# A change to a kernel

A Trainium2 kernel in Tile for eight cores. Each change is traced through the code before it is run; then its result is given, and at the end why.

## The inputs

From the reference program:

~~~python
kernel_name = 'mk_metaformer_d1_conv_nchw128_r4_de9199'
_drawn_inputs = setup_float32
def setup_float32(seed: int=0):
    np.random.seed(seed)
    _w = jnp.asarray
    def _rec_inputs():
        import jax
        import jax.numpy as jnp
        _gk = jax.random.key(0)
        x = -7.109e-05 + 0.9999 * jax.random.normal(jax.random.fold_in(_gk, 1), (8, 32, 64, 64), jnp.float32)
        return x
    x = _rec_inputs()
    def _L0_conv_setup():
        import jax, jax.numpy as jnp
        import numpy as np
        HEADS = 4
        DIM_HEAD = 32
        LN_EPS = 1e-05
        key = jax.random.key(0)
        k1, k2, k3 = jax.random.split(key, 3)
        B, C, T, F = (8, 32, 64, 64)
        hidden = HEADS * DIM_HEAD
        x = jax.random.normal(k1, (B, C, T, F), dtype=jnp.float32)
        w_qkv = jax.random.normal(k2, (hidden * 3, C), dtype=jnp.float32) * (1.0 / np.sqrt(C))
        b_qkv = jnp.zeros((hidden * 3,), dtype=jnp.float32)
        w_out = jax.random.normal(k3, (C, hidden), dtype=jnp.float32) * (1.0 / np.sqrt(hidden))
        b_out = jnp.zeros((C,), dtype=jnp.float32)
        g_ln = jnp.ones((C,), dtype=jnp.float32)
        return {'x': x, 'w_qkv': w_qkv, 'b_qkv': b_qkv, 'w_out': w_out, 'b_out': b_out, 'g_ln': g_ln}
    _L0_conv_all = _L0_conv_setup()
    _L0_conv_in = {k: v for k, v in _L0_conv_all.items() if k in ('w_qkv', 'b_qkv', 'w_out', 'b_out', 'g_ln')}
    del _L0_conv_all
    def _L0_ffn_setup():
        import jax, jax.numpy as jnp
        import numpy as np
        B, N, D, C, E, K = (8, 2048, 32, 32, 8, 2)
        key = jax.random.key(0)
        k0, k1, k2 = jax.random.split(key, 3)
        x = jax.random.normal(k0, (B, N, D), dtype=jnp.float32)
        router_w = jax.random.normal(k1, (D, E), dtype=jnp.float32) * 0.05
        router_b = jnp.zeros((E,), dtype=jnp.float32)
        expert_w = jax.random.normal(k2, (E, D, C), dtype=jnp.float32) * (1.0 / np.sqrt(D))
        expert_b = jnp.zeros((E, C), dtype=jnp.float32)
        return {'x': x, 'router_w': router_w, 'router_b': router_b, 'expert_w': expert_w, 'expert_b': expert_b}
    _L0_ffn_all = _L0_ffn_setup()
    _L0_ffn_in = {k: v for k, v in _L0_ffn_all.items() if k in ('router_w', 'router_b', 'expert_w', 'expert_b')}
    del _L0_ffn_all
    return {'x': x, 'L0_conv_w_qkv': _L0_conv_in['w_qkv'], 'L0_conv_b_qkv': _L0_conv_in['b_qkv'], 'L0_conv_w_out': _L0_conv_in['w_out'], 'L0_conv_b_out': _L0_conv_in['b_out'], 'L0_conv_g_ln': _L0_conv_in['g_ln'], 'L0_ffn_router_w': _L0_ffn_in['router_w'], 'L0_ffn_router_b': _L0_ffn_in['router_b'], 'L0_ffn_expert_w': _L0_ffn_in['expert_w'], 'L0_ffn_expert_b': _L0_ffn_in['expert_b']}
def setup_float32(seed=0):
    import zlib
    import numpy as np
    out = dict(_drawn_inputs(seed))
    spreads = {'L0_conv_b_qkv': (0.0, 2.0),
     'L0_conv_b_out': (0.0, 0.1),
     'L0_conv_g_ln': (1.0, 0.2),
     'L0_ffn_router_b': (0.0, 0.1),
     'L0_ffn_expert_b': (0.0, 0.1)}
    factors = {'L0_conv_w_qkv': 8.0, 'L0_conv_w_out': 8.0}
    for name, (base, spread) in spreads.items():
        noise = np.random.default_rng([zlib.crc32(name.encode()), seed]).standard_normal(out[name].shape)
        drawn = base * np.exp(spread * noise) if base else spread * noise
        out[name] = jnp.asarray(drawn.astype(out[name].dtype))
    for name, factor in factors.items():
        out[name] = (out[name] * factor).astype(out[name].dtype)
    return out
def setup_inputs():
    return {k: jnp.asarray(v).astype(jnp.bfloat16) for k, v in setup_float32(0).items()}
~~~

## The kernel

This version passes the check below.

~~~python
import numpy as np
import ml_dtypes
import concourse.bass as bass
from concourse import mybir
from concourse.libnrt import logical_to_physical_core_id, PhysicalAddress
from concourse.replica_groups import get_dma_mask_from_physical
F32 = mybir.dt.float32
F32R = mybir.dt.float32r
BF = mybir.dt.bfloat16
I32 = mybir.dt.int32
ACT = mybir.ActivationFunctionType
ALU = mybir.AluOpType
AX = mybir.AxisListType
ENG = mybir.EngineType
LN_EXP_SET = 6
NORM2_LIMIT = 160.0
def input_shard_spec():
    return {"x": (("core_a", "core_b", "hbm"), None, None, None)}
def kernel(tc, ins, outs):
    nc = tc.nc
    x_d = ins["x"]
    wqkv, bqkv = ins["L0_conv_w_qkv"], ins["L0_conv_b_qkv"]
    wout, bout, gln = ins["L0_conv_w_out"], ins["L0_conv_b_out"], ins["L0_conv_g_ln"]
    rw, rb = ins["L0_ffn_router_w"], ins["L0_ffn_router_b"]
    ew, eb = ins["L0_ffn_expert_w"], ins["L0_ffn_expert_b"]
    out = outs[0]
    p = np.arange(128)
    eye = np.eye(128)
    bdg = (p[:, None] // 32 == p[None, :] // 32).astype(np.float64)
    cen = eye - bdg / 32.0
    gm = (p[:, None] // 32 == np.arange(4)[None, :]).astype(np.float64)
    z = np.zeros((128, 44))
    for i in range(44):
        if i % 16 >= 12:
            z[:, i] = gm[:, i % 16 - 12]
    last = (p % 32 == 31).astype(np.float64)[:, None]
    sel = np.zeros((128, 4, 128))
    for t in range(4):
        for g in range(4):
            sel[32 * g + 4 * t + p // 32, t, p] = 1.0
    coef = np.ones((128, 2, 33))
    coef[:, 0, 32], coef[:, 1, 32] = 6.0 / 38.4, 0.0
    perm = ((p[:, None] % 32) * 4 + p[:, None] // 32 == p[None, :]).astype(np.float64)
    egm = (p[:, None] // 8 == np.arange(4)[None, :]).astype(np.float64)
    consts = np.concatenate([cen, bdg / 32.0, eye, gm, z, last, coef.reshape(128, 66), egm, perm], axis=1)
    NCB = consts.shape[1]
    cb_d = nc.inline_tensor(consts.astype(ml_dtypes.bfloat16), name="cst_b")
    se_d = nc.inline_tensor(sel.reshape(128, 512).astype(ml_dtypes.bfloat16), name="cst_e")
    with tc.sbuf_pool(name="per", bufs=1) as P, tc.sbuf_pool(name="wk", bufs=3) as W, \
            tc.psum_pool(name="pa", bufs=2) as PA, tc.psum_pool(name="pb", bufs=3) as PB, \
            tc.psum_pool(name="pc", bufs=1) as PC:
        nc.scalar.add_instruction(mybir.InstLoadActFuncSet(
            name=nc.get_next_instruction_name(), act_func_set_id=LN_EXP_SET, ins=[], outs=[]))
        wz = P.tile([128, 512], BF, name="wz")
        nc.vector.memset(wz[:], 0.0)
        xv = x_d[:, :, :, :].rearrange("b c (g t) f -> (b g) c (t f)", g=4)
        x = P.tile([128, 1024], BF, name="x")
        cb = P.tile([128, NCB], BF, name="cb")
        nc.sync.dma_start(out=x[:, 0:512], in_=xv[:, :, 0:512])
        nc.scalar.dma_start(out=cb[:], in_=cb_d[:, :])
        wb3 = P.tile([128, 3, 33], BF, name="wb3")
        nc.sync.dma_start(out=x[:, 512:1024], in_=xv[:, :, 512:1024])
        nc.scalar.dma_start(out=wb3[:, :, 0:32], in_=wqkv[:, :].rearrange("(s p) c -> p s c", s=3))
        nc.sync.dma_start(out=wb3[:, :, 32:33], in_=bqkv[:].rearrange("(s p) -> p s", s=3).unsqueeze(2))
        won = P.tile([32, 128], BF, name="won")
        nc.sync.dma_start(out=won[:], in_=wout[:, :])
        sel = P.tile([128, 4, 128], BF, name="sel")
        nc.sync.dma_start(out=sel[:].rearrange("p a b -> p (a b)"), in_=se_d[:, :])
        cenb, bdgb, ident = (cb[:, 128 * i:128 * i + 128] for i in range(3))
        gmb, zb, lastb = cb[:, 384:388], cb[:, 388:432], cb[:, 432:433]
        coef = cb[:, 433:499].rearrange("p (s c) -> p s c", s=2)
        egmb, permb = cb[0:32, 499:503], cb[:, 503:631]
        bog = P.tile([128, 2], BF, name="bog")
        nc.sync.dma_start(out=bog[:, 0:1], in_=bout[:].unsqueeze(0).unsqueeze(2).to_broadcast([4, 32, 1]))
        nc.sync.dma_start(out=bog[:, 1:2], in_=gln[:].unsqueeze(0).unsqueeze(2).to_broadcast([4, 32, 1]))
        rwr = P.tile([128, 8], BF, name="rwr")
        nc.sync.dma_start(out=rwr[:], in_=rw[:, :].unsqueeze(0).to_broadcast([4, 32, 8]))
        rbt = P.tile([128, 8], BF, name="rbt")
        nc.sync.dma_start(out=rbt[:], in_=rb[:].unsqueeze(0).to_broadcast([128, 8]))
        ebr = P.tile([32, 32], BF, name="ebr")
        nc.sync.dma_start(out=ebr[:], in_=eb[:, :].unsqueeze(0).to_broadcast([4, 8, 32]))
        ewr = P.tile([128, 8, 32], BF, name="ewr")
        for g in range(4):
            nc.gpsimd.dma_start(out=ewr[32 * g:32 * g + 32, :, :], in_=ew[:, :, :].rearrange("e d c -> d e c"))
        eps1 = P.tile([128, 1], F32, name="eps1")
        nc.vector.memset(eps1[:], 1e-6)
        eps2 = P.tile([128, 1], F32, name="eps2")
        nc.vector.memset(eps2[:], 1e-5)
        onec = P.tile([128, 1], BF, name="onec")
        nc.vector.memset(onec[:], 1.0)
        xt = P.tile([128, 32, 32], BF, name="xt")
        nc.gpsimd.memset(xt[:, :, 31:32], 1.0)
        order = tc.manual_schedule(engines={ENG.PE, ENG.Activation, ENG.DVE})
        order.__enter__()
        def warm(wd, n):
            for _ in range(n):
                nc.tensor.matmul(wd, wz[:, 0:128], wz[:, 0:wd.shape[-1]], start=True, stop=True)
        wd = PC.tile([128, 512], F32, name="pt")
        warm(wd[:], 5)
        xl = P.tile([128, 1024], BF, name="xl")
        wT = P.tile([128, 2, 128], BF, name="wT")
        wr = P.tile([128, 2, 4, 32], BF, name="wr")
        halves = [slice(0, 512), slice(512, 1024)]
        parts = [slice(0, 256), slice(256, 512), slice(512, 1024)]
        sq = P.tile([128, 1024], BF, name="sq")
        xcs = [PB.tile([128, 512], F32, name="b") for _ in range(3)]
        vas = [PA.tile([128, 512], F32, name="a") for _ in range(2)]
        lns = [P.tile([128, q.stop - q.start], F32, name="ln1%d" % q.start) for q in parts]
        rss = [P.tile([128, q.stop - q.start], F32, name="rs1%d" % q.start) for q in parts]
        def ln_1(i):
            nc.scalar.activation(lns[i][:], vas[i][:, 0:parts[i].stop - parts[i].start], ACT.Ln, bias=eps1[:, 0:1])
        def exp_1(i):
            nc.scalar.activation(rss[i][:], lns[i][:], ACT.Exp, scale=-0.5)
        def mul_1(i):
            nc.vector.tensor_tensor(xl[:, parts[i]], xcs[i][:, 0:parts[i].stop - parts[i].start], rss[i][:], ALU.mult)
        for i in range(2):
            nc.tensor.matmul(xcs[i][:, 0:256], cenb, x[:, parts[i]], start=True, stop=True)
            nc.scalar.activation(sq[:, parts[i]], xcs[i][:, 0:256], ACT.Square)
        nc.tensor.matmul(xcs[2][:], cenb, x[:, parts[2]], start=True, stop=True)
        for i in range(2):
            nc.tensor.matmul(vas[i][:, 0:256], bdgb, sq[:, parts[i]], start=True, stop=True)
        ln_1(0)
        ln_1(1)
        exp_1(0)
        exp_1(1)
        nc.vector.tensor_copy(wr[:], wb3[:, 0:2, 0:32].unsqueeze(2).to_broadcast([128, 2, 4, 32]))
        tp = PC.tile([128, 288], BF, name="pt")
        wtp = tp[:, 256:288]
        for i in range(2):
            nc.tensor.transpose(tp[:, 128 * i:128 * i + 128], wr[:, i].rearrange("p g c -> p (g c)"), ident)
        xcb = P.tile([128, 512], BF, name="xcb")
        nc.vector.tensor_copy(xcb[:], xcs[2][:])
        nc.vector.tensor_tensor(sq[:, parts[2]], xcb[:], xcb[:], ALU.mult)
        vas.append(PA.tile([128, 512], F32, name="a"))
        nc.tensor.transpose(wtp, won[:], ident[0:32, 0:32])
        nc.tensor.matmul(vas[2][:], bdgb, sq[:, parts[2]], start=True, stop=True)
        ln_1(2)
        exp_1(2)
        mul_1(0)
        nc.vector.tensor_copy(wT[:].rearrange("p a b -> p (a b)"), tp[:, 0:256])
        mul_1(1)
        bqf = P.tile([128, 1], F32, name="bqf")
        nc.vector.tensor_copy(bqf[:], wb3[:, 0, 32:33])
        wqT, wkT = wT[:, 0, :], wT[:, 1, :]
        bocg = P.tile([128, 1], F32, name="bocg")
        boc = bocg[:, 0:1]
        glf = P.tile([128, 1], F32, name="glf")
        wvr = P.tile([128, 4, 32], BF, name="wvr")
        gx = P.tile([128, 4, 33], BF, name="gx")
        nc.gpsimd.tensor_copy(gx[:, :, 32:33], lastb.unsqueeze(1).to_broadcast([128, 4, 1]))
        nc.gpsimd.tensor_tensor(wvr[:, :, 0:31], wb3[:, 2, 0:31].unsqueeze(1).to_broadcast([128, 4, 31]),
                                wb3[:, 2, 31:32].unsqueeze(1).to_broadcast([128, 4, 31]), ALU.subtract)
        nc.gpsimd.tensor_copy(wvr[:, :, 31:32], wb3[:, 2, 32:33].unsqueeze(1).to_broadcast([128, 4, 1]))
        nc.gpsimd.tensor_copy(glf[:], bog[:, 1:2])
        rww = P.tile([128, 288], BF, name="rww")
        nc.gpsimd.tensor_tensor(rww[:, 0:32].rearrange("p (g e) -> p g e", g=4), rwr[:].unsqueeze(1).to_broadcast([128, 4, 8]),
                                gmb.unsqueeze(2).to_broadcast([128, 4, 8]), ALU.mult)
        nc.gpsimd.tensor_copy(rww[:, 32:288].rearrange("p (o e) -> p o e", e=8), ewr[:].rearrange("p e o -> p o e"))
        cgr = P.tile([128, 128], F32R, name="cgr")
        nc.gpsimd.tensor_scalar(cgr[:], cenb, glf[:, 0:1], None, ALU.mult)
        gmn = P.tile([128, 4], BF, name="gmn")
        nc.gpsimd.tensor_scalar(gmn[:], gmb, 1.0 / 32.0, None, ALU.mult)
        dgr = P.tile([128, 128], F32R, name="dgr")
        nc.gpsimd.tensor_scalar(dgr[:], permb, glf[:, 0:1], None, ALU.mult)
        ebd = P.tile([32, 32, 4], BF, name="ebd")
        nc.gpsimd.tensor_tensor(ebd[:], ebr[:].unsqueeze(2).to_broadcast([32, 32, 4]),
                                egmb.unsqueeze(1).to_broadcast([32, 32, 4]), ALU.mult)
        cwx = P.tile([128, 288], BF, name="cwx")
        cwl = P.tile([128, 32], BF, name="cwl")
        cwt = P.tile([128, 288], F32R, name="cwt")
        qe = P.tile([128, 4, 1024], BF, name="qe")
        qn = P.tile([128, 4, 1024], BF, name="qn")
        pts = P.tile([128, 128], BF, name="pts")
        wos = P.tile([128, 1], F32, name="wos")
        woc = P.tile([128, 32], F32, name="woc")
        wom = P.tile([128, 4, 32], BF, name="wom")
        rk = P.tile([128, 1], F32, name="rk")
        mo = P.tile([128, 32], BF, name="mo")
        def grp(g):
            return slice(32 * g, 32 * g + 32)
        def q_exp(h, g2):
            s = halves[h]
            qc = PA.tile([128, 2, 512], F32, name="a")
            for i in range(2):
                g = 2 * g2 + i
                nc.tensor.matmul(qc[:, i, :], wqT[grp(g), :], xl[grp(g), s], start=True, stop=True)
            nc.scalar.activation(qe[:, 2 * g2:2 * g2 + 2, s], qc[:], ACT.Exp, bias=bqf[:, 0:1])
        def q_sums(h):
            sp = (PC.tile([128, 128], F32, name="pt") if h else PB.tile([128, 128], F32, name="b"))
            for t in range(4):
                for g in range(4):
                    nc.tensor.matmul(sp[grp(g), :], zb[:, 12 - 4 * t:44 - 4 * t],
                                     qe[:, g, 512 * h + 128 * t:512 * h + 128 * t + 128], start=t == 0, stop=t == 3)
            return sp
        def q_ln(sp):
            lq = W.tile([128, 128], F32, name="lq")
            nc.scalar.activation(lq[:], sp[:], ACT.Ln)
            return lq
        def q_recip(lq):
            rq = W.tile([128, 128], BF, name="rq")
            nc.scalar.activation(rq[:], lq[:], ACT.Exp, scale=-1.0)
            return rq
        def q_spread(g2, rq):
            rp = PA.tile([128, 2, 512], F32, name="a")
            for t in range(4):
                for i in range(2):
                    g = 2 * g2 + i
                    nc.tensor.matmul(rp[:, i, 128 * t:128 * t + 128], sel[grp(g), t, :], rq[grp(g), :], start=True, stop=True)
            return rp
        def q_spread1(g2, rq):
            rp = [PB.tile([128, 512], F32, name="b") for _ in range(2)]
            for t in range(4):
                for i in range(2):
                    g = 2 * g2 + i
                    nc.tensor.matmul(rp[i][:, 128 * t:128 * t + 128], sel[grp(g), t, :], rq[grp(g), :], start=True, stop=True)
            return rp
        def q_norm1(h, g, rp):
            nc.vector.tensor_tensor(qn[:, g, halves[h]], rp[:], qe[:, g, halves[h]], ALU.mult)
        def q_norm(h, g, rp):
            nc.vector.tensor_tensor(qn[:, g, halves[h]], rp[:, g % 2, :], qe[:, g, halves[h]], ALU.mult)
        def k_exp(hh, g2):
            kp = PA.tile([128, 2, 4, 128], F32, name="a")
            for t in range(4):
                b = 128 * (4 * hh + t)
                for i in range(2):
                    g = 2 * g2 + i
                    nc.tensor.matmul(kp[:, i, t, :], xl[grp(g), b:b + 128], wkT[grp(g), :], start=True, stop=True)
            ke = W.tile([128, 2, 4, 128], BF, name="ke")
            nc.scalar.activation(ke[:], kp[:], ACT.Exp)
            return ke
        def k_sums(pt, hh, g2, ke):
            for t in range(4):
                for i in range(2):
                    j = (2 * t + i) % 4
                    first = hh == 0 and g2 == 0 and t < 2
                    end = hh == 1 and g2 == 1 and t >= 2
                    nc.tensor.matmul(pt[grp(j), 0:128], xt[:, 16 * hh + 4 * t + 2 * g2 + i, :], ke[:, i, t, :], start=first, stop=end)
        wsq = P.tile([128, 2, 33], BF, name="wsq")
        wsf = P.tile([128, 2, 33], F32, name="wsf")
        wn2 = P.tile([128, 2], F32, name="wn2")
        bad = P.tile([128, 2], BF, name="bad")
        flag = P.tile([1, 1], I32, name="flag")
        def bound():
            nc.vector.tensor_tensor(wsq[:], wb3[:, 0:2, :], coef, ALU.mult)
            nc.vector.tensor_tensor(wsf[:], wsq[:], wb3[:, 0:2, :], ALU.mult)
            nc.vector.reduce_sum(wn2[:], wsf[:], AX.X)
            nc.vector.tensor_scalar(bad[:], wn2[:], NORM2_LIMIT, None, ALU.is_ge)
        def bound_pe():
            bdp = PB.tile([1, 1], F32, name="b")
            nc.tensor.matmul(bdp[:], onec[:], bad[:, 0:1], start=True, stop=False)
            nc.tensor.matmul(bdp[:], onec[:], bad[:, 1:2], start=False, stop=True)
            nc.vector.tensor_scalar(flag[:], bdp[:], 0.0, None, ALU.is_gt)
        def shifted_attention():
            wbd = P.tile([128, 2, 4, 128], BF, name="wbd")
            for i in range(2):
                nc.vector.tensor_tensor(wbd[:, i], wT[:, i].unsqueeze(1).to_broadcast([128, 4, 128]),
                                        gmb.unsqueeze(2).to_broadcast([128, 4, 128]), ALU.mult)
            wqb, wkb = (wbd[:, i].rearrange("p g m -> p (g m)") for i in range(2))
            ones = P.tile([128, 128], BF, name="ones")
            nc.vector.memset(ones[:], 1.0)
            mk8 = P.tile([128, 8], F32, name="mk8")
            for g in range(4):
                for h in range(2):
                    kc = PB.tile([128, 512], F32, name="b")
                    nc.tensor.matmul(kc[:], wbd[:, 1, g, :], xl[:, halves[h]], start=True, stop=True)
                    nc.vector.reduce_max(mk8[:, 2 * g + h:2 * g + h + 1], kc[:], AX.X)
            mk = P.tile([128, 1], BF, name="mk")
            nc.vector.reduce_max(mk[:], mk8[:], AX.X)
            mkp = PB.tile([1, 128], F32, name="b")
            nc.tensor.matmul(mkp[:], mk[:], ident, start=True, stop=True)
            nmk = P.tile([128, 128], BF, name="nmk")
            nc.vector.memset(nmk[:], 0.0)
            nc.vector.tensor_scalar(nmk[0:1, :], mkp[:], -1.0, None, ALU.mult)
            bqp = PB.tile([1, 128], BF, name="b")
            nc.tensor.transpose(bqp[:], wb3[:, 0, 32:33], ident)
            bqr = P.tile([128, 128], BF, name="bqr")
            nc.vector.memset(bqr[:], 0.0)
            nc.vector.tensor_copy(bqr[0:1, :], bqp[:])
            mq = P.tile([128, 8, 16], BF, name="mq")
            nmq = P.tile([128, 1024], BF, name="nmq")
            nc.vector.memset(nmq[:], 0.0)
            for t in range(8):
                qp = PB.tile([128, 512], F32, name="b")
                nc.tensor.matmul(qp[:], ones[:], bqr[:].unsqueeze(1).to_broadcast([128, 4, 128]), start=True, stop=False)
                nc.tensor.matmul(qp[:], xl[:, 128 * t:128 * t + 128], wqb, start=False, stop=True)
                nc.vector.reduce_max(mq[:, t, :], qp[:].rearrange("p (a d) -> p a d", d=32), AX.X)
            for h in range(2):
                mqp = PB.tile([16, 512], BF, name="b")
                for t in range(4):
                    nc.tensor.transpose(mqp[:, 128 * t:128 * t + 128], mq[:, 4 * h + t, :], ident)
                nc.vector.tensor_scalar(nmq[0:16, halves[h]], mqp[:], -1.0, None, ALU.mult)
            for h in range(2):
                for g in range(4):
                    qc = PB.tile([128, 512], F32, name="b")
                    nc.tensor.matmul(qc[:], sel[:, g, :], nmq[:, halves[h]], start=True, stop=False)
                    nc.tensor.matmul(qc[:], wbd[:, 0, g, :], xl[:, halves[h]], start=False, stop=True)
                    nc.scalar.activation(qe[:, g, halves[h]], qc[:], ACT.Exp, bias=bqf[:, 0:1])
            sp = PB.tile([128, 512], F32, name="b")
            for g in range(4):
                nc.tensor.matmul(sp[grp(g), :], zb[:, 12:44], qe[:, g, halves[0]], start=True, stop=True)
            rf = P.tile([128, 512], F32, name="rf")
            nc.vector.tensor_scalar(rf[:], sp[:], 0.5, None, ALU.max)
            nc.scalar.activation(rf[:], rf[:], ACT.Ln)
            rq = P.tile([128, 512], BF, name="rq5")
            nc.scalar.activation(rq[:], rf[:], ACT.Exp, scale=-1.0)
            for g in range(4):
                rp = PB.tile([128, 512], F32, name="b")
                nc.tensor.matmul(rp[:], sel[grp(g), 0, :], rq[grp(g), :], start=True, stop=True)
                nc.vector.tensor_tensor(qn[:, g, halves[0]], rp[:], qe[:, g, halves[0]], ALU.mult)
            pp = PC.tile([128, 512], F32, name="pt")
            for t in range(8):
                kp = PB.tile([128, 512], F32, name="b")
                nc.tensor.matmul(kp[:], ones[:], nmk[:].unsqueeze(1).to_broadcast([128, 4, 128]), start=True, stop=False)
                nc.tensor.matmul(kp[:], xl[:, 128 * t:128 * t + 128], wkb, start=False, stop=True)
                ke = W.tile([128, 512], BF, name="kes")
                nc.scalar.activation(ke[:], kp[:], ACT.Exp)
                nc.tensor.matmul(pp[:], xt[:, 4 * t:4 * t + 4, :].rearrange("p g c -> p (g c)"), ke[:], start=t == 0, stop=t == 7)
            for j in range(4):
                nc.vector.tensor_copy(pts[grp(j), :], pp[grp(j), 128 * j:128 * j + 128])
        def m_chain():
            mp = PB.tile([128, 33], F32, name="b")
            for h in range(4):
                nc.tensor.matmul(mp[grp(h), :], pts[:, grp(h)], gx[:, h, :], start=True, stop=True)
            nc.vector.reciprocal(rk[:], mp[:, 32:33])
            nc.vector.tensor_scalar(mo[:], mp[:, 0:32], rk[:, 0:1], None, ALU.mult)
        def forms():
            gxp = PB.tile([128, 128], F32, name="b")
            nc.tensor.matmul(gxp[:], wvr[:].rearrange("p j c -> p (j c)"), wom[:].rearrange("p h c -> p (h c)"), start=True, stop=True)
            nc.vector.tensor_copy(gx[:, :, 0:32], gxp[:].rearrange("p (h c) -> p h c", h=4))
            cwp = PB.tile([128, 288], F32, name="b")
            nc.tensor.matmul(cwp[:], cenb, rww[:], start=True, stop=True)
            nc.vector.tensor_copy(cwx[:], cwp[:])
            nc.vector.tensor_tensor(cwl[:], cwp[:, 0:32], cwx[:, 0:32], ALU.subtract)
            nc.vector.tensor_scalar(cwt[:], cwp[:], glf[:, 0:1], None, ALU.mult)
            bp = PB.tile([128, 1], F32, name="b")
            nc.tensor.matmul(bp[:], cenb, bog[:, 0:1], start=True, stop=True)
            nc.vector.tensor_copy(bocg[:, 0:1], bp[:])
        def attention():
            ke00 = k_exp(0, 0)
            forms()
            ke01 = k_exp(0, 1)
            sp = q_sums(0)
            lq = q_ln(sp)
            rq = q_recip(lq)
            pt = PC.tile([128, 512], F32, name="pt")
            ke10 = k_exp(1, 0)
            k_sums(pt, 0, 0, ke00)
            ke11 = k_exp(1, 1)
            ra, rb = q_spread1(0, rq)
            k_sums(pt, 0, 1, ke01)
            q_norm1(0, 0, ra)
            q_exp(1, 0)
            q_norm1(0, 1, rb)
            ra, rb = q_spread1(1, rq)
            k_sums(pt, 1, 0, ke10)
            q_norm1(0, 2, ra)
            q_exp(1, 1)
            k_sums(pt, 1, 1, ke11)
            nc.vector.tensor_copy(pts[:], pt[:, 0:128])
            q_norm1(0, 3, rb)
            m_chain()
        bound()
        q_exp(0, 0)
        nc.vector.reduce_sum(wos[:], wtp, AX.X)
        nc.vector.tensor_scalar(wos[:], wos[:], -1.0 / 32.0, None, ALU.mult)
        nc.vector.tensor_scalar(woc[:], wtp, wos[:, 0:1], 32.0 ** -0.5 / 4096.0, ALU.add, ALU.mult)
        nc.vector.tensor_tensor(wom[:], woc[:].unsqueeze(1).to_broadcast([128, 4, 32]),
                                gmb.unsqueeze(2).to_broadcast([128, 4, 32]), ALU.mult)
        bound_pe()
        mul_1(2)
        q_exp(0, 1)
        xtp = PC.tile([128, 32, 32], BF, name="pt")
        for t in range(4):
            nc.tensor.transpose(xtp[:, 4 * t:4 * t + 4, :].rearrange("p g c -> p (g c)"), xl[:, 128 * t:128 * t + 128], ident)
        nc.vector.tensor_copy(xt[:, 0:16, 0:31], xtp[:, 0:16, 0:31])
        for t in range(4, 8):
            nc.tensor.transpose(xtp[:, 4 * t:4 * t + 4, :].rearrange("p g c -> p (g c)"), xl[:, 128 * t:128 * t + 128], ident)
        need = nc.values_load(flag[0:1, 0:1], engines=(ENG.PE, ENG.Activation, ENG.DVE), min_val=0, max_val=1)
        nc.vector.tensor_copy(xt[:, 16:32, 0:31], xtp[:, 16:32, 0:31])
        with tc.If(need, preferred_fallthrough_block=False) as cmp:
            shifted_attention()
            forms()
            m_chain()
        with cmp.Else():
            attention()
        tmp = P.tile([128, 1024], F32R, name="tmp")
        gT = P.tile([32, 1024], BF, name="gT")
        ys = P.tile([128, 8, 1024], BF, name="ys")
        zt = P.tile([128, 8, 1024], BF, name="zt")
        G = [128, 4, 4, 8]
        class Half:
            def __init__(self, h, eng):
                self.h, self.s, self.eng = h, halves[h], eng
            def proj(self):
                self.op = PB.tile([128, 512], F32, name="b")
                for g in range(4):
                    nc.tensor.matmul(self.op[grp(g), :], mo[:], qn[:, g, self.s], start=True, stop=True)
            def square2(self):
                self.sq2 = W.tile([128, 512], BF, name="sq2")
                nc.scalar.activation(self.sq2[:], self.op[:], ACT.Square, bias=boc)
            def var2(self):
                self.va = PB.tile([128, 512], F32, name="b")
                nc.tensor.matmul(self.va[:], bdgb, self.sq2[:], start=True, stop=True)
            def ln2(self):
                self.ln = W.tile([128, 512], F32, name="ln512")
                nc.scalar.activation(self.ln[:], self.va[:], ACT.Ln, bias=eps2[:, 0:1])
            def exp2(self):
                self.rs = W.tile([128, 512], F32, name="rs512")
                nc.scalar.activation(self.rs[:], self.ln[:], ACT.Exp, scale=-0.5)
            def norm2(self):
                nc.vector.scalar_tensor_tensor(tmp[:, self.s], self.op[:], boc, self.rs[:], ALU.add, ALU.mult)
            def center(self):
                self.tc = PB.tile([128, 512], F32, name="b")
                nc.tensor.matmul(self.tc[:], cenb, x[:, self.s], start=True, stop=False)
            def center_tmp(self):
                nc.tensor.matmul(self.tc[:], cgr[:], tmp[:, self.s], start=False, stop=True)
            def square3(self):
                self.sq3 = W.tile([128, 512], BF, name="sq3")
                nc.scalar.activation(self.sq3[:], self.tc[:], ACT.Square)
            def logits(self):
                self.lv = PC.tile([128, 4, 36], F32, name="pt")
                for t in range(4):
                    c = slice(512 * self.h + 128 * t, 512 * self.h + 128 * t + 128)
                    nc.tensor.matmul(self.lv[:, t, 0:32], x[:, c], cwx[:, 0:32], start=True, stop=False)
                    nc.tensor.matmul(self.lv[:, t, 0:32], x[:, c], cwl[:], start=False, stop=False)
                    nc.tensor.matmul(self.lv[:, t, 0:32], tmp[:, c], cwt[:, 0:32], start=False, stop=True)
            def var3(self):
                for t in range(4):
                    nc.tensor.matmul(self.lv[:, t, 32:36], self.sq3[:, 128 * t:128 * t + 128], gmn[:], start=True, stop=True)
            def dev3(self):
                l3 = W.tile([128, 4, 4], F32, name="l3")
                nc.scalar.activation(l3[:], self.lv[:, :, 32:36], ACT.Ln, bias=eps2[:, 0:1])
                self.r3 = W.tile([128, 4, 4], F32, name="r3")
                nc.scalar.activation(self.r3[:], l3[:], ACT.Exp, scale=-0.5)
            def experts(self, u):
                y = [PA.tile([128, 2, 2, 256], F32, name="a") for _ in range(2)]
                for k in range(2):
                    for g in range(4):
                        b = 512 * self.h + 128 * (2 * u + k)
                        nc.tensor.matmul(y[g // 2][:, g % 2, k, :], x[grp(g), b:b + 128], cwx[grp(g), 32:288], start=True, stop=False)
                    for g in range(4):
                        b = 512 * self.h + 128 * (2 * u + k)
                        nc.tensor.matmul(y[g // 2][:, g % 2, k, :], tmp[grp(g), b:b + 128], cwt[grp(g), 32:288], start=False, stop=True)
                return y
            def copy(self, u, g2, y):
                k = 4 * self.h + 2 * u
                nc.scalar.copy(ys[:, k:k + 2].rearrange("p t (g c) -> p g t c", g=4)[:, 2 * g2:2 * g2 + 2], y[:])
            def scores(self):
                lr = W.tile(G, F32, name="lr")
                nc.vector.tensor_tensor(lr[:], self.lv[:, :, 0:32].rearrange("p t (g e) -> p t g e", e=8),
                                        self.r3[:].unsqueeze(3).to_broadcast(G), ALU.mult)
                self.lg = W.tile(G, F32, name="lg")
                nc.vector.tensor_tensor(self.lg[:], lr[:], rbt[:].unsqueeze(1).unsqueeze(2).to_broadcast(G), ALU.add)
            def tops(self):
                self.mx = W.tile([128, 4, 4, 8], F32, name="mx")
                for t in range(4):
                    for g in range(4):
                        nc.vector.max(self.mx[:, t, g, :], self.lg[:, t, g, :])
            def shifted(self):
                m1, m2 = self.mx[:, :, :, 0:1], self.mx[:, :, :, 1:2]
                self.dd = W.tile([128, 4, 4, 9], F32, name="dd")
                nc.vector.tensor_tensor(self.dd[:, :, :, 8:9], m2, m1, ALU.subtract)
                nc.vector.tensor_tensor(self.dd[:, :, :, 0:8], self.lg[:], m1.to_broadcast(G), ALU.subtract)
                self.k2 = W.tile(G, F32, name="k2")
                nc.vector.tensor_tensor(self.k2[:], self.lg[:], m2.to_broadcast(G), ALU.is_ge)
            def exps(self):
                self.ex = W.tile([128, 4, 4, 9], F32, name="ex")
                nc.scalar.activation(self.ex[:], self.dd[:], ACT.Exp)
            def gates(self):
                dn = W.tile([128, 4, 4], F32, name="dn")
                nc.vector.tensor_scalar(dn[:], self.ex[:, :, :, 8], 1.0, None, ALU.add)
                em = W.tile(G, F32, name="em")
                self.eng.tensor_tensor(em[:], self.ex[:, :, :, 0:8], self.k2[:], ALU.mult)
                nc.vector.reciprocal(dn[:], dn[:])
                dr = W.tile([128, 4, 4], F32, name="dr")
                nc.vector.tensor_tensor(dr[:], dn[:], self.r3[:], ALU.mult)
                self.gr = W.tile(G, BF, name="gr")
                nc.vector.tensor_tensor(self.gr[:], em[:], dr[:].unsqueeze(3).to_broadcast(G), ALU.mult)
                self.gt = W.tile(G, BF, name="gt")
                self.eng.tensor_tensor(self.gt[:], em[:], dn[:].unsqueeze(3).to_broadcast(G), ALU.mult)
            def times(self, t, eng):
                k = 4 * self.h + t
                eng.tensor_tensor(zt[:, k, :].rearrange("p (o g e) -> p g o e", g=4, e=8),
                                  ys[:, k, :].rearrange("p (g o e) -> p g o e", g=4, e=8),
                                  self.gr[:, t].unsqueeze(2).to_broadcast([128, 4, 32, 8]), ALU.mult)
            def turn_pe(self):
                self.gtp = PC.tile([32, 512], BF, name="pt")
                for t in range(4):
                    nc.tensor.transpose(self.gtp[:, 128 * t:128 * t + 128], self.gt[:, t].rearrange("p g e -> p (g e)"), ident)
            def turn_copy(self):
                nc.scalar.copy(gT[:, self.s], self.gtp[:])
        class Chunk:
            def __init__(self, s):
                self.s, self.w = s, s.stop - s.start
            def residual(self):
                self.fp = PB.tile([128, self.w], F32, name="b")
                nc.tensor.matmul(self.fp[:], permb, x[:, self.s], start=True, stop=False)
                nc.tensor.matmul(self.fp[:], dgr[:], tmp[:, self.s], start=False, stop=False)
            def bias(self, last=False):
                nc.tensor.matmul(self.fp[:], ebd[:].rearrange("p c g -> p (c g)"), gT[:, self.s], start=False, stop=last)
            def add(self, i, last=False):
                k = self.s.start // 128 + i
                for e in range(8):
                    nc.tensor.matmul(self.fp[:, 128 * i:128 * i + 128], zt[:, k, :].rearrange("p (m e) -> p m e", e=8)[:, :, e],
                                     ident, start=False, stop=last and e == 7)
            def finish(self):
                f = own[:, self.s]
                nc.scalar.copy(f, self.fp[:])
                return f
        chunks = [slice(256 * i, 256 * i + 256) for i in range(4)]
        own = P.tile([128, 1024], BF, name="own")
        recv = [P.tile([128, 8, c.stop - c.start], BF, name="recv%d" % c.start) for c in chunks]
        A, B = Half(0, nc.gpsimd), Half(1, nc.vector)
        C = [Chunk(c) for c in chunks]
        wd = PB.tile([128, 256], F32, name="b")
        def idle(n):
            warm(wd[:], n)
        A.proj()
        A.square2()
        sp = q_sums(1)
        idle(3)
        lq = q_ln(sp)
        rq = q_recip(lq)
        A.var2()
        A.ln2()
        A.exp2()
        r0 = q_spread(0, rq)
        A.center()
        r1 = q_spread(1, rq)
        q_norm(1, 0, r0)
        idle(5)
        A.norm2()
        A.center_tmp()
        A.square3()
        A.logits()
        q_norm(1, 1, r0)
        q_norm(1, 2, r1)
        q_norm(1, 3, r1)
        idle(2)
        A.var3()
        A.dev3()
        idle(2)
        B.proj()
        A.scores()
        B.square2()
        y0 = A.experts(0)
        A.tops()
        idle(2)
        B.var2()
        B.ln2()
        A.copy(0, 0, y0[0])
        B.center()
        A.shifted()
        idle(9)
        A.exps()
        B.exp2()
        A.copy(0, 1, y0[1])
        A.gates()
        B.norm2()
        B.center_tmp()
        B.square3()
        B.logits()
        B.var3()
        B.dev3()
        y1 = A.experts(1)
        A.times(0, nc.vector)
        A.times(1, nc.vector)
        A.copy(1, 0, y1[0])
        A.copy(1, 1, y1[1])
        A.turn_pe()
        A.times(2, nc.gpsimd)
        C[0].residual()
        C[0].add(0)
        B.scores()
        B.tops()
        y0 = B.experts(0)
        C[0].add(1)
        B.shifted()
        B.exps()
        B.copy(0, 0, y0[0])
        A.turn_copy()
        B.copy(0, 1, y0[1])
        A.times(3, nc.vector)
        C[0].bias(True)
        fin = [C[0].finish()]
        y1 = B.experts(1)
        C[1].residual()
        C[1].bias()
        C[1].add(1)
        B.gates()
        B.times(0, nc.vector)
        C[1].add(0, True)
        B.copy(1, 0, y1[0])
        B.times(1, nc.vector)
        B.copy(1, 1, y1[1])
        B.turn_pe()
        fin.append(C[1].finish())
        C[2].residual()
        C[2].add(0)
        B.turn_copy()
        B.times(2, nc.vector)
        C[2].add(1)
        C[2].bias(True)
        B.times(3, nc.vector)
        C[3].residual()
        C[3].bias()
        C[3].add(0)
        fin.append(C[2].finish())
        C[3].add(1, True)
        fin.append(C[3].finish())
        order.__exit__(None, None, None)
        pid = nc.sync.partition_id()
        with tc.collective(replica_groups=[list(range(8))], shared_outs=[r[:] for r in recv], sems=len(chunks)) as cc:
            for arm in tc.SwitchCoreId([ENG.Pool], n=128):
                rank = arm.logical % 8
                base = arm.logical - rank
                me = arm.pa.phys
                if rank:
                    to = logical_to_physical_core_id(base)
                    pa = PhysicalAddress.from_phys(to)
                    for i in range(len(chunks)):
                        cc.remote_dma(recv[i][:, rank, :], fin[i], remote_sem=cc.sems[i], pid=pa.pnc,
                                      routing_id=pa.rid, dma_engine_mask=get_dma_mask_from_physical(me, to))
                else:
                    n = sum(bin(get_dma_mask_from_physical(logical_to_physical_core_id(base + r), me)).count("1")
                            for r in range(1, 8))
                    cc.wait_entry_barrier(synchronizes=[r[:] for r in recv])
                    for i in range(len(chunks)):
                        cc.wait_inc(cc.sems[i], n, acquire=[recv[i][:]])
        ov = out[:, :, :, :].rearrange("b c t f -> b (c t f)").rearrange("b (p j) -> p b j", p=128)
        with tc.If(pid == 0):
            for i, s in enumerate(chunks):
                nc.sync.dma_start(out=ov[:, 1:8, s], in_=recv[i][:, 1:8, :])
                if i % 2:
                    s2 = slice(chunks[i - 1].start, s.stop)
                    nc.sync.dma_start(out=ov[:, 0, s2], in_=own[:, s2])
~~~

## The check

Each version is built for the chip and then run in the instruction-level simulator with its race detector on. The run must end, and the outputs must be finite and agree with the reference within bounds. A version can fail by a data race, a semaphore race, a deadlock, NaN or inf, wrong values, a read of memory that it has not written, or a refusal by the build. The simulator fills memory that was never written with NaN and refuses most reads of bytes that still belong to an earlier tile. Tile gives a tile its slot at its first write; tiles of one tag take their slots in the order in which the code first writes them, while other ready work may be reordered; a deadlock over slots is found when the kernel is built. The race detector takes semaphore waits and drains, with what follows from them, as order. Queue order serves between TensorE's matmuls and transposes, except in the row-tile case below; on another engine it does not order a compute instruction's write after an earlier compute instruction's read, whatever the distance. It also counts as data races, when nothing orders them, two engines on one PSUM bank and 32-partition quadrant, reads included; two matmuls from different row tiles of one tiling mode into one bank and quadrant; and two Pool instructions in which different Q7 cores both read or both write the same 16 partitions, the cores being counted from each operand's start partition. A wait on an engine's compute instruction covers its earlier compute instructions. Most reads of SBUF or PSUM bytes last written under another tensor's name are refused, padding included.

## Change 1, to the kernel above

~~~diff
--- before.py
+++ after.py
@@ -95,8 +95,8 @@
         def warm(wd, n):
             for _ in range(n):
                 nc.tensor.matmul(wd, wz[:, 0:128], wz[:, 0:wd.shape[-1]], start=True, stop=True)
-        wd = PC.tile([128, 512], F32, name="pt")
-        warm(wd[:], 5)
+        wd0 = PC.tile([128, 512], F32, name="pt")
+        warm(wd0[:], 5)
         xl = P.tile([128, 1024], BF, name="xl")
         wT = P.tile([128, 2, 128], BF, name="wT")
         wr = P.tile([128, 2, 4, 32], BF, name="wr")
@@ -335,54 +335,59 @@
             bp = PB.tile([128, 1], F32, name="b")
             nc.tensor.matmul(bp[:], cenb, bog[:, 0:1], start=True, stop=True)
             nc.vector.tensor_copy(bocg[:, 0:1], bp[:])
-        def attention():
-            ke00 = k_exp(0, 0)
-            forms()
+        def attention(ke00):
             ke01 = k_exp(0, 1)
             sp = q_sums(0)
             lq = q_ln(sp)
             rq = q_recip(lq)
+            forms()
             pt = PC.tile([128, 512], F32, name="pt")
+            k_sums(pt, 0, 0, ke00)
             ke10 = k_exp(1, 0)
-            k_sums(pt, 0, 0, ke00)
+            ra, rb = q_spread1(0, rq)
             ke11 = k_exp(1, 1)
-            ra, rb = q_spread1(0, rq)
             k_sums(pt, 0, 1, ke01)
             q_norm1(0, 0, ra)
             q_exp(1, 0)
             q_norm1(0, 1, rb)
-            ra, rb = q_spread1(1, rq)
             k_sums(pt, 1, 0, ke10)
-            q_norm1(0, 2, ra)
             q_exp(1, 1)
             k_sums(pt, 1, 1, ke11)
+            ra, rb = q_spread1(1, rq)
             nc.vector.tensor_copy(pts[:], pt[:, 0:128])
+            q_norm1(0, 2, ra)
             q_norm1(0, 3, rb)
             m_chain()
+        wd = PB.tile([128, 256], F32, name="b")
+        def idle(n):
+            warm(wd[:], n)
         bound()
+        idle(5)
         q_exp(0, 0)
+        idle(6)
+        mul_1(2)
+        q_exp(0, 1)
+        bound_pe()
         nc.vector.reduce_sum(wos[:], wtp, AX.X)
         nc.vector.tensor_scalar(wos[:], wos[:], -1.0 / 32.0, None, ALU.mult)
         nc.vector.tensor_scalar(woc[:], wtp, wos[:, 0:1], 32.0 ** -0.5 / 4096.0, ALU.add, ALU.mult)
         nc.vector.tensor_tensor(wom[:], woc[:].unsqueeze(1).to_broadcast([128, 4, 32]),
                                 gmb.unsqueeze(2).to_broadcast([128, 4, 32]), ALU.mult)
-        bound_pe()
-        mul_1(2)
-        q_exp(0, 1)
         xtp = PC.tile([128, 32, 32], BF, name="pt")
         for t in range(4):
             nc.tensor.transpose(xtp[:, 4 * t:4 * t + 4, :].rearrange("p g c -> p (g c)"), xl[:, 128 * t:128 * t + 128], ident)
         nc.vector.tensor_copy(xt[:, 0:16, 0:31], xtp[:, 0:16, 0:31])
         for t in range(4, 8):
             nc.tensor.transpose(xtp[:, 4 * t:4 * t + 4, :].rearrange("p g c -> p (g c)"), xl[:, 128 * t:128 * t + 128], ident)
+        nc.vector.tensor_copy(xt[:, 16:32, 0:31], xtp[:, 16:32, 0:31])
         need = nc.values_load(flag[0:1, 0:1], engines=(ENG.PE, ENG.Activation, ENG.DVE), min_val=0, max_val=1)
-        nc.vector.tensor_copy(xt[:, 16:32, 0:31], xtp[:, 16:32, 0:31])
+        ke00 = k_exp(0, 0)
         with tc.If(need, preferred_fallthrough_block=False) as cmp:
             shifted_attention()
             forms()
             m_chain()
         with cmp.Else():
-            attention()
+            attention(ke00)
         tmp = P.tile([128, 1024], F32R, name="tmp")
         gT = P.tile([32, 1024], BF, name="gT")
         ys = P.tile([128, 8, 1024], BF, name="ys")
@@ -513,12 +518,10 @@
         A, B = Half(0, nc.gpsimd), Half(1, nc.vector)
         C = [Chunk(c) for c in chunks]
         wd = PB.tile([128, 256], F32, name="b")
-        def idle(n):
-            warm(wd[:], n)
         A.proj()
         A.square2()
         sp = q_sums(1)
-        idle(3)
+        idle(5)
         lq = q_ln(sp)
         rq = q_recip(lq)
         A.var2()
@@ -528,7 +531,7 @@
         A.center()
         r1 = q_spread(1, rq)
         q_norm(1, 0, r0)
-        idle(5)
+        idle(10)
         A.norm2()
         A.center_tmp()
         A.square3()
@@ -539,7 +542,7 @@
         idle(2)
         A.var3()
         A.dev3()
-        idle(2)
+        idle(3)
         B.proj()
         A.scores()
         B.square2()
@@ -557,12 +560,14 @@
         A.copy(0, 1, y0[1])
         A.gates()
         B.norm2()
+        y1 = A.experts(1)
+        idle(3)
         B.center_tmp()
         B.square3()
         B.logits()
+        idle(2)
         B.var3()
         B.dev3()
-        y1 = A.experts(1)
         A.times(0, nc.vector)
         A.times(1, nc.vector)
         A.copy(1, 0, y1[0])
@@ -571,15 +576,15 @@
         A.times(2, nc.gpsimd)
         C[0].residual()
         C[0].add(0)
+        C[0].add(1)
         B.scores()
         B.tops()
         y0 = B.experts(0)
-        C[0].add(1)
         B.shifted()
         B.exps()
         B.copy(0, 0, y0[0])
+        B.copy(0, 1, y0[1])
         A.turn_copy()
-        B.copy(0, 1, y0[1])
         A.times(3, nc.vector)
         C[0].bias(True)
         fin = [C[0].finish()]
~~~

### Trace

1. Hunks in order.
 - H1: `wd` becomes `wd0`, tag "pt", pool PC.
 - H2: `attention(ke00)` reorders `forms`, `k_sums`, `q_spread1`, `q_norm1`. A new `wd` in PB tag "b" gets `idle(5)` and `idle(6)`. `bound_pe` moves behind `q_exp(0, 1)`, and the wos/woc/wom lines behind that. The second xt copy moves before `values_load`. `ke00 = k_exp(0, 0)` moves before the If.
 - H3: the later `def idle` goes, and some counts change.
 - H4: `A.experts(1)` moves ahead of `B.center_tmp`, with `idle(3)` and `idle(2)` near it.
 - H5: `C[0].add(1)` moves before `B.scores`; `B.copy(0, 1, ...)` and `A.turn_copy()` swap.

2. PSUM budget: PA has 2 slots of 4 KiB (4 banks), PB 3 banks, PC 1 bank, so 8 in all. The new `wd` is [128,256] F32, 1 KiB, and adds no bank. It shares tag "b".

3. H1 and names. `idle` closes over the kernel's variable `wd`. Early calls see the first PB tile; after the If, `wd = PB.tile(...)` rebinds it before `idle(5)`, so each call writes its own live tile. `wd0` keeps the "pt" slot until `tp`, as `wd` did. Closed by the rebinding line standing ahead of the later calls.

4. Does the early `wd` find a slot? `xcs[0..2]` hold all three PB slots. `idle(5)` follows `mul_1(0)` in code, the last reader of `xcs[0]`; the ACT Square read is older still. PE waits there for DVE `mul_1(0)`, which needs `exp_1(0)` on ACT, issued long before, and no later PE work. `bdp` then takes the bank of `xcs[1]`, free after `mul_1(1)`. `xcs[2]` is freed by `mul_1(2)`. No cycle.

5. `wd` has no reader. Is its successor ordered? The next owner of its bank is written by PE too. The first PB owners following it, with the Else arm taken, are `bdp`, `sp`, `gxp`, `cwp`, `bp`: all have K=128 (`onec`, `zb`, `wvr`, `cenb`), so no 32-row tile directly follows the full-array writes there. The PSUM page of the Trainium skill says matmuls start and complete in program order, so these writes land in order.

6. PA around the early part. `vas[2]` took slot 0 after `ln_1(0)`; `q_exp(0,0)` takes slot 1 after `ln_1(1)`; `q_exp(0,1)` takes slot 0 after `ln_1(2)`; `k_exp(0,0)` takes slot 1 after the first q exponential. Every freeing ACT instruction is earlier on ACT's queue. DVE runs `bound`, `mul_1(2)`, flag, then wos/woc; the flag waits for `bound_pe` on PE, behind `q_exp(0,1)`, whose inputs are `xl` half 0 and `wqT`, already written. PE's transposes into `xtp` wait for `tp`, whose last reader is woc, written in code before `xtp`. Transposes t=4..7 read `xl[:, 512:1024]`, written by `mul_1(2)` ahead. Consistent.

7. `ke00` lives across the If. Tag "ke" has 3 slots and four tiles. If `ke00` frees inside the Else, `k_sums(pt, 0, 0, ke00)` precedes `ke11`, so the fourth tile gets its slot. And if its slot is held until the whole If ends? Then `ke01` and `ke10` fill the other two, and the ACT write of `ke11` needs `ke01` released by `k_sums(pt, 0, 1, ke01)`. On PE that follows only the matmuls of `k_exp(1,1)`, which write `kp` in PA and do not need the `ke11` tile; it reads `xt`, `ke01`, `pt`. So PE reaches it while ACT waits. No cycle in either case. The shifted arm uses tag "kes" and never reads `ke00`.

8. PB in the Else: sp, gxp, cwp, bp, ra, rb, ra', rb', mp. bp waits for `q_ln(sp)`, earlier on ACT. ra and rb wait for the gx and cwx/cwl/cwt copies on DVE, issued first. ra' follows the bocg copy, rb' follows `q_norm1(0, 0, ra)`, mp follows `q_norm1(0, 1, rb)`. DVE then runs pts, `q_norm1(0,2)`, `q_norm1(0,3)`. pts needs `k_sums(1,1)`, which precedes the second `q_spread1` on PE. Row tiles: `rp[i]` takes only g = 2·g2+i, so each bank has one row tile per tile lifetime, with DVE's read between lifetimes.

9. Accumulation in `pt`: the call order stays 00, 01, 10, 11. For hh=0, g2=0: t=0 gives j=0,1 and t=1 gives j=2,3 with start, one start per quadrant; t=2 and t=3 add; the last call stops at t≥2. The other matmuls between them go to other banks. `gx` from `forms` is still written before `m_chain`.

10. H3 and H4: the second `wd` now lives until `idle(2)` after `B.logits`. Does it starve PB? After `B.center()` there is no new PB tile until `C[0].residual()`, and `B.center()` already ran with `wd` live for `idle(9)`. Both new calls come before the residual. `A.experts(1)` needs both y0 slots: `A.copy(0,0)` and `A.copy(0,1)` stand on ACT before `B.square3`, the instruction that waits for the later PE work. `A.exps` and `B.exp2` ahead of `A.copy(0,1)` need only older results. `tmp` columns 256..511 come from `A.norm2`; `B.norm2` writes 512 onwards. In `y[g // 2][:, g % 2, k, :]` each bank meets a single g.

11. H5: `C[0].add(1)` reads `zt` row 1 from `A.times(1, nc.vector)`, which DVE issues before `B.scores`. `A.turn_pe` on PE waits for B's `lv` to be read by `B.scores`; DVE reaches that without any PE work after `turn_pe`, since times 0 and 1 need only `ys` copies. Bias remains the last addition with stop. In the ACT swap, `B.copy(0,1)` needs only `B.experts(0)`, which precedes `C[0].bias`; `turn_copy` needs `turn_pe`. `B.experts(1)` comes after both copies on PE.

12. `values_load` still follows the flag write; the moved xt copy writes xt[:, 16:32] ahead of all readers. Riskiest is `ke00`, written before the If and read in one arm, with a fourth tile on three slots; `k_sums(pt, 0, 0, ke00)` before `ke11`, and `k_sums(pt, 0, 1, ke01)` independent of ACT's `ke11`, close it. The forecast is a pass, with slight doubt left over tile lifetime across the branch.

Verdict before the run: it passes the check (chance of passing: 88 in 100).

### Result

The version passed the check.

## Why change 1 passed

A near version deadlocked:

~~~text
concourse.bass_interp.DeadlockException: Deadlock detected!
Tile b_306 (needed by I-299, BassTileConditionalBlock from kernel.py::385) is waiting for a slot of tag 'b' (without tag= or offset=, a tile's tag is its name) of pool 'pb' (bufs=3); only 1 of that tag's slots is held (by b_232), but this control-flow block can't start until as many are free as its body uses.
If the tiles on a line above must be live at the same time, raise bufs= for their tag or give some of them another tag.
Core 0, ins I-662, InstMatmult from kernel.py::402 deadlocked waiting for instruction I-606, InstTensorTensor from kernel.py::218 to complete in instruction I-662
[cut]
~~~

From that version to this one:

~~~diff
--- before.py
+++ after.py
@@ -518,4 +518,5 @@
         A, B = Half(0, nc.gpsimd), Half(1, nc.vector)
         C = [Chunk(c) for c in chunks]
+        wd = PB.tile([128, 256], F32, name="b")
         A.proj()
         A.square2()
~~~

The place likeliest to break is the lifetime of the early `wd` that the change adds in tag "b" (pool PB, 3 slots). `idle` calls `warm(wd[:], n)`, so it writes whatever tile `wd` names at the call.

Here the second `wd = PB.tile([128, 256], F32, name="b")`, after the If, rebinds it. The early tile's last write is then `idle(6)`, before `tc.If(need, ...)`, and its slot is free when the block starts.

The near version differs only in lacking that line. There `idle(5)` after `q_sums(1)` and the later idles write the early tile, which stays live across the If.

The message states the deciding rule: "this control-flow block can't start until as many are free as its body uses". It says one slot of 'b' is held, by b_232. That is the early `wd`: it is the only 'b' tile that the near version uses both before and after the If, since `xcs` and `bdp` have their last readers before it. Two free slots are still too few, so the body uses all three (`sp`, `gxp`, `cwp` and `bp` are among its tiles), and `BassTileConditionalBlock` I-299 waits for a slot that only writes after it can release. I-662 and I-606 are likely knock-on waits.

The kernel before the change created its PB `wd` only after the If, so nothing of that tag crossed the block. Tile finds this deadlock while building, so no program reaches a chip.

The trace in hindsight. Step 3 decided it: it quotes the rebinding line and says "each call writes its own live tile". It treats this as a question of names, though; neither it nor step 4 says that the early tile must be released before the If because the block needs its slots free at entry. Step 12 ranks `ke00` as riskiest instead.



Step 7's second branch ("held until the whole If ends") argues instruction by instruction without the block's entry rule, so it rests on a guess. The pass settles step 12's doubt about `ke00` crossing the branch for the build and simulator, but not which of step 7's two cases applies.

To carry over. When a change lets a helper write a pool tile both before and after a Tile If, check that the tile is rebound in between, because a tile live across the If holds a slot the block may need free before it can start.
